# A change to a kernel

A Trainium2 kernel in raw Bass. Each change is traced through the code before it is run; then its result is given, and at the end why.

## The inputs

From the reference program:

~~~python
kernel_name = 'mk_adaln_ffn_d2_seqx_r4_2b4a86'
~~~

The reference program's inputs, by name, type and shape:

~~~text
x: float32 [2, 1024, 256]
fside_16xSxS_0: float32 [16, 1024, 1024]
cond_64: float32 [2, 64]
mask_BxS_bk0: bool [2, 1024]
L0_cond_g_in: float32 [256]
L0_cond_null_attn_bias: float32 [16]
L0_cond_Wq: float32 [256, 1024]
L0_cond_Wkv: float32 [256, 128]
L0_cond_Wo: float32 [1024, 256]
L0_cond_g_out: float32 [256]
L0_ffn_norm_weight: float32 [256]
L0_ffn_router_weight: float32 [16, 256]
L0_ffn_router_bias: float32 [16]
L0_ffn_fc1_weight: float32 [16, 1024, 256]
L0_ffn_fc1_bias: float32 [16, 1024]
L0_ffn_fc2_weight: float32 [16, 256, 1024]
L0_ffn_fc2_bias: float32 [16, 256]
L1_cond_wt: float32 [8, 256]
L1_cond_wg: float32 [8, 64]
L1_cond_w_gate: float32 [8, 256, 128]
L1_cond_w_up: float32 [8, 256, 128]
L1_cond_w_down: float32 [8, 128, 256]
L1_cond_sw_gate: float32 [256, 256]
L1_cond_sw_up: float32 [256, 256]
L1_cond_sw_down: float32 [256, 256]
L1_ffn_w_router: float32 [256, 8]
L1_ffn_w1: float32 [8, 256, 1024]
L1_ffn_b1: float32 [8, 1024]
L1_ffn_w2: float32 [8, 1024, 256]
L1_ffn_b2: float32 [8, 256]
~~~

## The kernel

This version passes the check below. Parts that the changes do not touch are left out, as marked.

~~~python
from contextlib import ExitStack
import concourse.bass as bass
from concourse import mybir
P = 128
F32 = mybir.dt.float32
I32 = mybir.dt.int32
U32 = mybir.dt.uint32
U8 = mybir.dt.uint8
F32R = mybir.dt.float32r
HIGH = -4096
ALU = mybir.AluOpType
ACT = mybir.ActivationFunctionType
AX = mybir.AxisListType.X
ds = bass.ds
B, N, D = 2, 1024, 256
KD = D // P
T = B * N // P
QT = N // P
H, DH = 16, 64
# ... lines 20 to 22 left out
E1, M1 = 8, 128
# ... lines 24 to 38 left out
def bcast(ap, n):
    return ap.unsqueeze(2).to_broadcast([ap.shape[0], ap.shape[1], n])
def repeat(ap, n):
    return ap.unsqueeze(1).to_broadcast([ap.shape[0], n, ap.shape[1]])
def done(n):
    return n + 1
def moe_kernel(nc, x, bias, cond, condT, mask, g_in, null_bias, wq, wkv, wo, g_out, norm_w, rw, rb,
               w1, b1, w2, b2, wt, wg, wgate, wup, wdown, wr, v1, c1, v2, c2, out, upto="end"):
    with ExitStack() as ctx:
        def sem(name):
            return ctx.enter_context(nc.semaphore(name))
        def sb(name, shape, dt=F32, into=ctx):
            return into.enter_context(nc.sbuf_tensor(name, shape, dt))
        def ps(name, shape, into):
            return into.enter_context(nc.psum_tensor(name, shape, F32))
# ... lines 54 to 59 left out
        x_sb = sb("x_sb", [P, T, D])
        ident = sb("ident", [P, P])
# ... lines 62 to 93 left out
        lg_all = sb("lg", [P, T + 1, E0], into=mid)
        LT_all = sb("LT", [E0, B * N + P], into=mid)
        lg, LT = lg_all[:, 0:T], LT_all[:, 0:B * N]
# ... lines 97 to 194 left out
        with ExitStack() as ph:
# ... lines 196 to 223 left out
            pt, pk, pv, pn = [pS[:, n] for n in range(4)]
# ... lines 225 to 252 left out
                def link(ins):
                    steps[0] += 1
                    ins.then_inc(moments, 1)
                    dve.wait_ge(moments, steps[0])
# ... lines 257 to 278 left out
            def keys_values_act(act):
# ... lines 280 to 285 left out
                for half in range(2):
                    rows = slice(half * DH, (half + 1) * DH)
# ... lines 288 to 322 left out
            with nc.Block() as block:
# ... lines 324 to 360 left out
                def _(pe):
# ... lines 362 to 366 left out
                    def route(n):
# ... lines 368 to 441 left out
                def _(act):
                    keys_values_act(act)
                    last = act.alloc_register("act_last")
# ... lines 445 to 451 left out
                    def rows_out(n, to, rows):
                        act.wait_ge(f_step, n * FSTEP + FSTEP)
                        act.dma_start(to, rows).then_inc(row_out, 16)
                    def dead_rows_out(n):
                        with act.If(n < 1):
                            act.wait_ge(f_step, FSTEP)
                            act.dma_start(table[0:B * N, 0:D].rearrange("(t p) d -> p t d", p=P),
                                          repeat(row[:], T)).then_inc(dead_rows, 16)
                    def dead_logits(n):
                        with act.If(n < 1):
                            act.wait_ge(lt_kept, 1)
                            act.activation(lg[:], repeat(lg_all[:, T], T), ACT.Copy).then_inc(dead_kept, 1)
                            act.wait_ge(q_done, done(1))
                            act.activation(LT[:].rearrange("e (t p) -> e t p", p=P), repeat(LT_all[:, B * N:], T),
                                           ACT.Copy).then_inc(dead_kept, 1)
                    def queries(b, qt, nq):
                        root(nq, 9)
                        act.wait_ge(q_proj, nq + 1)
                        for g in range(2):
                            act.activation(qT[:, 4 * g:4 * g + 4].rearrange("p c q -> p (c q)"), pT[:, g], ACT.Copy,
                                           scale=DH ** -0.5).then_inc(q_ready, 1)
                        root(nq, 22)
                        dead_rows_out(nq)
                    def keys(b, qt, kt, nq, nk):
# ... lines 476 to 480 left out
                        def keep(g):
                            act.wait_ge(t_done, nk * 4 + g + 1)
                            if g >= 2:
                                act.wait_ge(pv_done, done(nk * 4 + g - 1))
                            act.activation(PT[:, g % 2].rearrange("p h q -> p (h q)"), pT[:, g % 2], ACT.Copy).then_inc(pt_ready, 1)
# ... lines 486 to 491 left out
                    def after(b, qt, nq, nk):
                        columns(nq)
                        act.wait_ge(ot_done, nq * 2 + 4)
                        act.activation(OT[:, FC // 2:FC].rearrange("p c q -> p (c q)"), pT[:, 1], ACT.Copy).then_inc(ot_high, 1)
# ... lines 496 to 509 left out
                def _(dve):
                    keys_values_dve(dve)
                    def moments_of(at, rows):
                        dve.bn_stats(st6[:], rows).then_inc(f_step, 1)
                        dve.wait_ge(f_step, at + 1)
                        dve.tensor_tensor(mv[:, 1:2], st6[:, 1:2], st6[:, 4:5], ALU.add).then_inc(f_step, 1)
                        dve.tensor_tensor(mv[:, 2:3], st6[:, 1:2], st6[:, 4:5], ALU.subtract).then_inc(f_step, 1)
                        dve.tensor_tensor(mv[:, 4:5], st6[:, 2:3], st6[:, 5:6], ALU.add).then_inc(f_step, 1)
                        dve.wait_ge(f_step, at + 4)
                        dve.tensor_scalar(mv[:, 0:1], mv[:, 1:2], 0.5, None, ALU.mult).then_inc(f_step, 1)
                        dve.tensor_tensor(mv[:, 3:4], mv[:, 2:3], mv[:, 2:3], ALU.mult).then_inc(f_step, 1)
                        dve.tensor_scalar(mv[:, 5:6], mv[:, 4:5], 1.0 / D, EPS, ALU.mult, ALU.add).then_inc(f_step, 1)
                        dve.wait_ge(f_step, at + 7)
                    last = dve.alloc_register("dve_last")
                    dve.reg_mov(last, T)
                    def turned(n):
                        dve.wait_ge(ot_done, 2 * n + 1)
                        dve.tensor_copy(OT[:, 0:FC // 2].rearrange("p c q -> p (c q)"), pT[:, 0]).then_inc(ot_ready, 1)
                    def norms(n, heads_done):
                        at = n * FSTEP
                        dve.wait_ge(o_proj, heads_done)
                        dve.tensor_copy(yr[:], pO[:, 0, 0:D]).then_inc(f_step, 1)
                        dve.wait_ge(f_step, at + 1)
                        moments_of(at + 1, yr[:])
                        dve.scalar_tensor_tensor(mv[:, 5:6], mv[:, 3:4], 0.25, mv[:, 5:6], ALU.mult, ALU.add).then_inc(f_step, 1)
                        dve.wait_ge(f_root, n * 2 + 1)
                        dve.reciprocal(mv[:, 7:8], mv[:, 6:7]).then_inc(f_step, 1)
                        dve.wait_ge(f_step, at + 10)
                        dve.tensor_scalar(yr[:], yr[:], mv[:, 0:1], mv[:, 7:8], ALU.subtract, ALU.mult).then_inc(f_step, 1)
                        dve.wait_ge(f_step, at + 11)
                        dve.tensor_tensor(yr[:], yr[:], go_b[:], ALU.mult).then_inc(f_step, 1)
                        dve.wait_ge(f_step, at + 12)
                        moments_of(at + 12, yr[:])
                        dve.tensor_tensor(mv[:, 4:5], mv[:, 0:1], mv[:, 0:1], ALU.mult).then_inc(f_step, 1)
                        dve.scalar_tensor_tensor(mv[:, 5:6], mv[:, 3:4], 0.25, mv[:, 5:6], ALU.mult, ALU.add).then_inc(f_step, 1)
                        dve.wait_ge(f_step, at + 21)
                        dve.tensor_tensor(mv[:, 5:6], mv[:, 5:6], mv[:, 4:5], ALU.add).then_inc(f_step, 1)
                        dve.wait_ge(f_root, n * 2 + 2)
                        dve.reciprocal(mv[:, 7:8], mv[:, 6:7]).then_inc(f_step, 1)
                        dve.wait_ge(f_step, at + 23)
                        dve.wait_ge(row_out, done(n * 16))
                        dve.scalar_tensor_tensor(row[:], yr[:], mv[:, 7:8], nw_b[:], ALU.mult, ALU.mult).then_inc(f_step, 1)
                    def router(n):
                        dve.wait_ge(lg_done, n + 1)
                        dve.tensor_tensor(lgr[:], pS[:, 1, 0:E0], rb_b[:], ALU.add).then_inc(lg_row, 1)
                    def keep(n):
                        tile = dve.snap(last)
                        dve.wait_ge(lg_row, n + 1)
                        dve.tensor_scalar(lg_all[:, ds(tile, 1)].rearrange("p a e -> p (a e)"), lgr[:], 1.0, None,
                                          ALU.mult).then_inc(lt_kept, 1)
                        dve.wait_ge(lt_done, n + 1)
                        dve.tensor_scalar(LT_all[:, ds(tile * P, P)], pS[0:E0, 2, 0:P], 1.0, None,
                                          ALU.mult).then_inc(q_done, 1)
# ... lines 563 to 621 left out
                    def after(b, qt, nq, nk):
# ... lines 623 to 626 left out
                        dve.tensor_tensor(O[:], O[:], bcast(st[:, RL], DH), ALU.mult).then_inc(o_ready, 1)
# ... lines 628 to 641 left out
        with ExitStack() as picked:
            b1_sb = sb("b1_sb", [P, E0, FC], into=picked)
            b2_sb = sb("b2_sb", [P, E0, D], into=picked)
            with ExitStack() as ph:
# ... lines 646 to 669 left out
                soft, soft_exp, gates_out, step, e_in, chunk_in, lists_in, pe_step, c_step = [
                    sem(n) for n in ("soft", "soft_exp", "gates_out", "pick_step", "e_in", "chunk_in", "lists_in",
# ... lines 672 to 674 left out
                with nc.Block() as block:
                    @block.sync
                    def _(sp):
# ... lines 678 to 681 left out
                        sp.dma_start(table[0:B * N, D:ROW].rearrange("(t p) e -> p t e", p=P), lg[:]).then_inc(gates_out, 16)
# ... lines 683 to 708 left out
                    def _(dve):
                        dve.tensor_reduce(top[:, 0], lg[:], AX, ALU.max).then_inc(soft, 1)
                        dve.wait_ge(soft, 1)
                        dve.tensor_tensor(lg[:], lg[:], bcast(top[:, 0], E0), ALU.subtract).then_inc(soft, 1)
                        dve.wait_ge(soft_exp, 1)
                        dve.tensor_reduce(top[:, 0], lg[:], AX, ALU.add).then_inc(soft, 1)
# ... lines 715 to 717 left out
                        dve.tensor_tensor(lg[:], lg[:], bcast(top[:, 1], E0), ALU.mult).then_inc(soft, 1)
# ... lines 719 to 722 left out
                        def link(ins):
                            put(ins)
                            dve.wait_ge(step, steps[0])
# ... lines 726 to 787 left out
                    def _(act):
                        act.wait_ge(soft, 2)
                        act.activation(lg[:], lg[:], ACT.Exp).then_inc(soft_exp, 1)
                    @block.tensor
                    def _(pe):
# ... lines 793 to 804 left out
                        pe.transpose(pv[:, 2 * P:3 * P], place[:, 1], ident[:]).then_inc(pe_step, 1)
# ... lines 806 to 818 left out
            def expert_phase(tag, src, width, dst, out_width, gidx, sidx, gates, from_row, b1t, b2t, w1t, w2t,
                             experts, act_fn, counts):
                with ExitStack() as ph:
# ... lines 822 to 831 left out
                    (gathered, turned, xt_ready, fc1_done, gelu_done, fc2_done, y_read, yg_ready, scattered, gi_set,
                     si_set, spare_set) = [sem(f"{tag}_{n}") for n in names]
# ... lines 834 to 854 left out
                    with nc.Block() as block:
# ... lines 856 to 868 left out
                        def _(pool):
                            def gather(j, n):
                                pool.tensor_copy(gi[:], gidx[:, ds(j, 1)] if not isinstance(j, int) else gidx[:, j:j + 1]).then_inc(gi_set, 1)
# ... lines 872 to 877 left out
                            pool.wait_ge(turned, 1)
# ... lines 879 to 881 left out
                            def body(j, e, u):
                                pool.wait_ge(turned, j + 2)
# ... lines 884 to 897 left out
                        def _(pe):
                            def turn(j):
# ... lines 900 to 902 left out
                                ins.then_inc(turned, 1)
# ... lines 904 to 922 left out
                        def _(act):
                            def body(j, e, u):
                                act.wait_ge(fc2_done, done(j))
                                for c in range(FC):
                                    if c % 4 == 0:
                                        act.wait_ge(fc1_done, j * 2 + c // 4 + 1)
                                    act.activation(hT[:, c], pH[:, c // 4, (c % 4) * P:(c % 4 + 1) * P], act_fn,
                                                   bias=b1t[:, ds(e, 1), c]).then_inc(gelu_done, 1)
                            per_block(act, "act", body)
                        @block.vector
                        def _(dve):
                            def column(j):
                                dve.wait_ge(turned, j + 1)
# ... lines 936 to 943 left out
                            def body(j, e, u):
# ... lines 945 to 951 left out
                                gate = gates[:, ds(j, 1)]
# ... lines 953 to 958 left out
            expert_phase("m", table[0:B * N, :], ROW, acc0, D + 1, idx, idx, gtab, True, b1_sb, b2_sb, w1, w2,
# ... lines 960 to 965 left out
        lg = sb("lg2", [P, T, E1], into=late)
        oh = sb("oh", [P, 2, T, E1], into=late)
        best2 = sb("best2", [P, 2, T], into=late)
        red = sb("red", [P, 2, T], into=late)
        scr = sb("scr", [P, T, E1], into=late)
        rev = sb("rev", [P, E1], into=late)
        c1_sb = sb("c1_sb", [P, E1, FC], into=late)
        c2_sb = sb("c2_sb", [P, E1, KD], into=late)
        dense = ctx.enter_context(ExitStack())
        xc = sb("xc", [P, T, D], into=dense)
# ... lines 976 to 982 stand in the diff
            link_exp()
            link(dve.tensor_reduce(red[:, 0], lg[:], AX, ALU.add))
            link(dve.reciprocal(red[:, 1], red[:, 0]))
            link(dve.tensor_tensor(lg[:], lg[:], bcast(red[:, 1], E1), ALU.mult))
        def top_two(dve, link):
            for n in range(2):
                link(dve.tensor_reduce(best2[:, n], lg[:], AX, ALU.max))
                link(dve.tensor_tensor(scr[:], lg[:], bcast(best2[:, n], E1), ALU.is_equal))
                link(dve.tensor_tensor(scr[:], scr[:], repeat(rev[:], T), ALU.mult))
                link(dve.tensor_reduce(red[:, 0], scr[:], AX, ALU.max))
# ... lines 993 to 999 stand in the diff
        TC = CH // P
        GW = 2 * KD * M1 + D
        cw = sb("cw", [P, 2, GW], into=dense)
        cw_in = [sem(f"cw_in{u}") for u in range(2)]
        def load_gated(eng, e, u):
            one = ds(e, 1)
            eng.dma_start(cw[:, u, 0:KD * M1].rearrange("p (k m) -> p k m", k=KD),
                          wgate[one].rearrange("a (k p) m -> p (a k) m", p=P)).then_inc(cw_in[u], 16)
            eng.dma_start(cw[:, u, KD * M1:2 * KD * M1].rearrange("p (k m) -> p k m", k=KD),
# ... lines 1009 to 1086 stand in the diff
            f_in, f_step, cond_done, cond_kept, f_exp = [
                sem(f"f_{n}") for n in ("in", "step", "cond_done", "cond_kept", "exp")]
            cparts = sb("cparts", [P, 2, 2, GW], F32R, into=ph)
            spent = sums[:].rearrange("p t d -> p (t d)")
            half = TC * (D + 1)
            hid = spent[:, 0:2 * CH].rearrange("p (u n) -> p u n", u=2)
            ga = spent[:, half:half + CH]
# ... lines 1094 to 1100 stand in the diff
                                        "hid_ready", "hi_ready", "lo_ready", "down_done", "acc_done")]
            def all_steps(eng, body):
                def pair(r, peeled):
                    for u in range(2):
                        for c in range(NCH):
                            body(2 * r + u, (2 * r + u) * NCH + c, u, c, peeled and u == 1)
                pair(0, False)
                with eng.Fori(1, EG // 2 - 1) as r:
                    pair(r, False)
                pair(EG // 2 - 1, True)
            def gated_sync(sp):
                for u in range(RING):
                    load_expert(sp, v1, v2, u, u)
                with sp.Fori(0, EG // 2 - 1) as r:
                    for u in range(2):
                        sp.wait_ge(w_split, 2 * r + u + 1)
                        load_gated(sp, 2 * r + u + 2, u)
                sp.wait_ge(result_set, 16)
            def rest_of_weights(pool, e, u):
                pool.wait_ge(w_kept, e + 1)
                pool.tensor_tensor(cparts[:, u, 1], cw[:, u], cparts[:, u, 0], ALU.subtract).then_inc(w_split, 1)
            def gated_pool(pool):
                def body(e, s, u, c, last):
                    if c == 1 and not last:
# ... lines 1125 to 1127 left out
                    pool.tensor_tensor(hidl[:, c % 2], hid[:, c % 2], hidh[:, c % 2], ALU.subtract).then_inc(lo_ready, 1)
                rest_of_weights(pool, 0, 0)
                all_steps(pool, body)
            def gated_tensor(pe):
                def up(u, c):
                    chunk = slice(c * CH, (c + 1) * CH)
                    for n, pp in enumerate((pG, pU)):
                        for k in range(KD):
                            at = slice((n * KD + k) * M1, (n * KD + k + 1) * M1)
                            for wn, xn in ((0, 1), (1, 0), (0, 0)):
# ... lines 1138 to 1157 stand in the diff
                        for hn, wn in ((hidl, 0), (hidh, 1), (hidh, 0)):
                            ins = pe.matmul(pY[:, c % 2, j // 2, (j % 2) * D:(j % 2 + 1) * D], hn[:, c % 2, j * P:(j + 1) * P],
                                            cparts[:, u, wn, 2 * KD * M1:GW], start=(hn is hidl), stop=(hn is hidh and wn == 0))
                    ins.then_inc(down_done, 1)
                all_steps(pe, body)
            def gated_scalar(act):
                def keep(u, e, arrived):
                    act.wait_ge(cw_in[u], arrived)
                    act.activation(cparts[:, u, 0], cw[:, u], ACT.Copy).then_inc(w_kept, 1)
                def body(e, s, u, c, last):
# ... lines 1168 to 1184 stand in the diff
                    dve.wait_ge(lk_ready, s + 1)
                    if not isinstance(s, int) or s >= 2:
# ... lines 1187 to 1193 stand in the diff
                    dve.wait_ge(down_done, s + 3)
                    dve.wait_ge(acc_done, done(s + 1))
                    for j in range(4):
                        t = 4 * c + j
                        ins = dve.scalar_tensor_tensor(xc[:, t], pY[:, c % 2, j // 2, (j % 2) * D:(j % 2 + 1) * D],
                                                       W[:, t, ds(e, 1)], xc[:, t], ALU.mult, ALU.add)
                    ins.then_inc(acc_done, 1)
                    if isinstance(s, int):
                        gates(s)
                all_steps(dve, body)
            with nc.Block() as block:
                @block.sync
# ... lines 1206 to 1225 stand in the diff
                    sp.dma_start(ytab.rearrange("(t p) d -> p t d", p=P), xc[:]).then_inc(y_out, 16)
                    sp.wait_ge(y_out, 16)
                @block.gpsimd
# ... lines 1229 to 1234 stand in the diff
                @block.vector
                def _(dve):
                    steps = [0]
                    def link(ins):
# ... lines 1239 to 1249 stand in the diff
                        link(dve.tensor_tensor(den[:, 0, ts], den[:, 0, ts], sums[:, ts, D], ALU.add))
# ... lines 1251 to 1272 stand in the diff
                        if s in (1, 3):
                            n = s // 2
                            link(dve.tensor_reduce(best2[:, n], lg[:], AX, ALU.max))
                            link(dve.tensor_tensor(scr[:], lg[:], bcast(best2[:, n], E1), ALU.is_equal))
                            link(dve.tensor_tensor(scr[:], scr[:], repeat(rev[:], T), ALU.mult))
                        if s in (2, 4):
                            n = s // 2 - 1
                            link(dve.tensor_reduce(red[:, 0], scr[:], AX, ALU.max))
                            link(dve.tensor_tensor(oh[:, n], scr[:], bcast(red[:, 0], E1), ALU.is_equal))
                            if n == 0:
                                link(dve.scalar_tensor_tensor(lg[:], oh[:, 0], -4.0, lg[:], ALU.mult, ALU.add))
                        if s == 5:
                            link(dve.tensor_tensor(red[:, 0], best2[:, 0], best2[:, 1], ALU.add))
                            link(dve.tensor_scalar(red[:, 0], red[:, 0], 1e-20, None, ALU.add))
                            link(dve.reciprocal(red[:, 1], red[:, 0]))
                            for n in range(2):
                                link(dve.tensor_tensor(best2[:, n], best2[:, n], red[:, 1], ALU.mult))
                        if s == 6:
# ... lines 1291 to 1327 stand in the diff
        w1h = sb("w1h", [P, 2, KD, F0], F32R, into=late)
        w1l = sb("w1l", [P, 2, KD, F0], F32R, into=late)
        w2h = sb("w2h", [P, 2, FC, D], F32R, into=late)
        w2l = sb("w2l", [P, 2, FC, D], F32R, into=late)
        w_hi, w_lo = sem("w_hi"), sem("w_lo")
        W_ROUND = E0 // RING
        def keep_high(act, e):
            act.wait_ge(w_in[e % RING], 32 * (W_ROUND + 1 + e // RING))
            act.activation(w1h[:, e % 2].rearrange("p k f -> p (k f)"),
                           w1_sb[:, e % RING].rearrange("p k f -> p (k f)"), ACT.Copy).then_inc(w_hi, 1)
            act.activation(w2h[:, e % 2].rearrange("p c d -> p (c d)"),
                           w2_sb[:, e % RING].rearrange("p c d -> p (c d)"), ACT.Copy).then_inc(w_hi, 1)
        def low_first(eng, e, n):
            eng.wait_ge(w_hi, 2 * n + 1)
            eng.tensor_tensor(w1l[:, e % 2].rearrange("p k f -> p (k f)"), w1_sb[:, e % RING].rearrange("p k f -> p (k f)"),
                              w1h[:, e % 2].rearrange("p k f -> p (k f)"), ALU.subtract).then_inc(w_lo, 1)
        def low_second(eng, e, n):
            eng.wait_ge(w_hi, 2 * n + 2)
            eng.tensor_tensor(w2l[:, e % 2].rearrange("p c d -> p (c d)"), w2_sb[:, e % RING].rearrange("p c d -> p (c d)"),
                              w2h[:, e % 2].rearrange("p c d -> p (c d)"), ALU.subtract).then_inc(w_lo, 1)
# ... lines 1348 to 1352 left out
        with ExitStack() as ph:
            before = sb("before", [P, P], into=ph)
# ... lines 1355 to 1361 left out
            at = sb("at", [P, 2, T], into=ph)
# ... lines 1363 to 1371 left out
            (h_const, h_step, h_exp, counted, a_ready, a_used) = [sem(f"h_{n}") for n in (
                "const", "step", "exp", "counted", "a_ready", "a_used")]
            m_ready = sem("h_m_ready")
            b_ready = sem("h_b_ready")
            g_ready = sem("h_g_ready")
            with nc.Block() as block:
# ... lines 1378 to 1398 left out
                    def link(ins):
                        steps[0] += 1
                        ins.then_inc(h_step, 1)
                        dve.wait_ge(h_step, steps[0])
# ... lines 1403 to 1450 left out
                def _(act):
                    act.wait_ge(h_step, 2)
                    act.activation(lg[:], lg[:], ACT.Exp).then_inc(h_exp, 1)
# ... lines 1454 to 1461 left out
                def _(pe):
# ... lines 1463 to 1466 left out
                    for t in range(T):
                        if t % TC == 0:
                            pe.wait_ge(a_ready, 2 * (t // TC) + 2)
                            pe.wait_ge(g_ready, 2 * (t // TC) + 2)
# ... lines 1471 to 1476 left out
        with ExitStack() as ph:
# ... lines 1478 to 1490 left out
            (gathered, turned, xh_ready, x_ready, fc1_done, gelu_done, hh_ready, h_ready, fc2_done, y_biased, y_turned,
             yg_ready, scattered, gi_set, si_set, y_zero) = [sem(f"n_{n}") for n in (
# ... lines 1493 to 1506 left out
            with nc.Block() as block:
# ... lines 1508 to 1516 left out
                def _(pool):
# ... lines 1518 to 1538 left out
                    pool.wait_ge(turned, 1)
                    pool.wait_ge(gathered, 16 * NSUB)
                    gather(1)
                    def body(j, e, first):
                        scatter(j)
                        pool.wait_ge(turned, j + 2)
# ... lines 1545 to 1552 left out
                def _(pe):
                    def turn(j):
# ... lines 1555 to 1559 left out
                        ins.then_inc(turned, 1)
# ... lines 1561 to 1599 left out
                def _(act):
                    def columns(j):
                        act.wait_ge(turned, j + 1)
                        act.activation(xh[:], pX[:, :, 0:WIDE], ACT.Copy).then_inc(xh_ready, 1)
                    columns(0)
                    def body(j, e, first):
                        for c in range(FC):
                            act.wait_ge(fc1_done, j * FC + c + 1)
                            act.activation(h[:, c], pH[:, c % 4, 0:WIDE], ACT.Gelu_apprx_tanh,
                                           bias=c1_sb[:, e, c:c + 1]).then_inc(gelu_done, 1)
# ... lines 1610 to 1615 left out
                def _(dve):
                    def columns(j):
                        dve.wait_ge(xh_ready, j + 1)
                        dve.tensor_tensor(xl[:], pX[:, :, 0:WIDE], xh[:], ALU.subtract).then_inc(x_ready, 1)
# ... lines 1620 to 1628 left out
                    def body(j, e, first):
                        for p in range(FC // 2):
# ... lines 1631 to 1636 left out
                            dve.tensor_tensor(hl[:, two], h[:, two], hh[:, two], ALU.subtract).then_inc(h_ready, 1)
# ... lines 1638 to 1682 left out
~~~

## The check

Each version is built for the chip and then run in the instruction-level simulator with its race detector on. The run must end, and the outputs must be finite and agree with the reference within bounds. A version can fail by a data race, a semaphore race, a deadlock, NaN or inf, wrong values, a read of memory that it has not written, or a refusal by the build. The simulator fills memory that was never written with NaN and refuses most reads of bytes that still belong to an earlier tile.

## Change 1, to the kernel above

~~~diff
--- before.py
+++ after.py
@@ -976,7 +976,6 @@
         late_const = sem("late_const")
         c_late = sem("c_late")
         result_set = sem("result_set")
-        x_split, x_kept = sem("x_split"), sem("x_kept")
         def softmax(dve, link, link_exp):
             link(dve.tensor_reduce(red[:, 0], lg[:], AX, ALU.max))
             link(dve.tensor_tensor(lg[:], lg[:], bcast(red[:, 0], E1), ALU.subtract))
@@ -993,7 +992,6 @@
                 link(dve.tensor_tensor(oh[:, n], scr[:], bcast(red[:, 0], E1), ALU.is_equal))
                 if n == 0:
                     link(dve.scalar_tensor_tensor(lg[:], oh[:, 0], -4.0, lg[:], ALU.mult, ALU.add))
-        x1T = sb("x1T", [P, KD, B * N], into=dense)
         xparts = sb("xparts", [P, 2, KD, B * N], F32R, into=dense)
         NCH, CH = 4, 512
         STEPS = EG * NCH
@@ -1009,78 +1007,73 @@
                           wup[one].rearrange("a (k p) m -> p (a k) m", p=P)).then_inc(cw_in[u], 16)
             eng.dma_start(cw[:, u, 2 * KD * M1:GW], wdown[one].rearrange("a p d -> p (a d)")).then_inc(cw_in[u], 16)
         class Logits:
-            def __init__(self, tag, ph, rows, router, banks, cond_bias=None, shared=None):
-                self.rows, self.router, self.cond_bias = rows, router, cond_bias
-                self.lT = shared.lT if shared else sb(tag + "lT", [E1, 2, CH], into=ph)
-                self.pt = shared.pt if shared else ps(tag + "pt", [P, 2, KD, 512], ph)
-                self.pl, self.pb = banks[:, 0:2], banks[:, 2]
-                self.row_ready, self.turned, self.low_ready, self.high_ready, self.lg_done, self.lt_ready, self.back = [
-                    sem(tag + n) for n in ("row_ready", "turned", "low_ready", "high_ready", "lg_done", "lt_ready", "back")]
+            def __init__(self, tag, rows, router, router_low, places, banks, lT, cond_bias=None):
+                self.rows, self.router, self.router_low, self.cond_bias, self.lT = rows, router, router_low, cond_bias, lT
+                self.places, self.pl, self.pb = places, banks[:, 0:2], banks[:, 2]
+                self.turned, self.high, self.low, self.lg_done, self.lt_ready, self.back, self.taken = [
+                    sem(tag + n) for n in ("turned", "high", "low", "lg_done", "lt_ready", "back", "taken")]
+            def pe_turn(self, pe, c):
+                for k in range(KD):
+                    for i in range(TC):
+                        ins = pe.transpose(self.places[c][:, k, i * P:(i + 1) * P],
+                                           self.rows[:, TC * c + i, k * P:(k + 1) * P], ident[:])
+                ins.then_inc(self.turned, 1)
+            def act_high(self, act, c):
+                at = slice(CH * c, CH * c + CH)
+                act.wait_ge(self.turned, c + 1)
+                act.activation(xparts[:, 0, :, at], self.places[c], ACT.Copy).then_inc(self.high, 1)
+            def dve_low(self, dve, c):
+                at = slice(CH * c, CH * c + CH)
+                dve.wait_ge(self.high, c + 1)
+                dve.tensor_tensor(xparts[:, 1, :, at], self.places[c], xparts[:, 0, :, at], ALU.subtract).then_inc(self.low, 1)
             def pe_logits(self, pe, c):
-                pe.wait_ge(self.low_ready, c + 1)
-                pe.wait_ge(self.high_ready, c + 1)
-                for k in range(KD):
-                    ins = pe.matmul(self.pl[0:E1, c % 2], self.router[:, k], x1T[:, k, c * CH:(c + 1) * CH],
-                                    start=(k == 0), stop=(k == KD - 1))
+                pe.wait_ge(self.router_low, 1)
+                pe.wait_ge(self.low, c + 1)
+                if c >= 2:
+                    pe.wait_ge(self.lt_ready, c - 1)
+                at = slice(CH * c, CH * c + CH)
+                for n in range(2):
+                    for k in range(KD):
+                        ins = pe.matmul(self.pl[0:2 * E1, c % 2], self.router[:, k], xparts[:, n, k, at],
+                                        start=(n == 0 and k == 0), stop=(n == 1 and k == KD - 1))
                 ins.then_inc(self.lg_done, 1)
+            def act_keep(self, act, c):
+                act.wait_ge(self.lg_done, c + 1)
+                if c >= 2:
+                    act.wait_ge(self.back, c - 1)
+                bias = 0.0 if self.cond_bias is None else self.cond_bias[:, c * CH // N:c * CH // N + 1]
+                act.activation(self.lT[:, c % 2], self.pl[0:2 * E1, c % 2], ACT.Identity, bias=bias).then_inc(self.lt_ready, 1)
             def pe_back(self, pe, c):
                 pe.wait_ge(self.lt_ready, c + 1)
                 for i in range(TC):
                     t = TC * c + i
-                    ins = pe.transpose(self.pb[:, t * E1:(t + 1) * E1], self.lT[:, c % 2, i * P:(i + 1) * P],
-                                       ident[0:E1, 0:E1])
+                    ins = pe.transpose(self.pb[:, t * 2 * E1:(t + 1) * 2 * E1], self.lT[:, c % 2, i * P:(i + 1) * P],
+                                       ident[0:2 * E1, 0:2 * E1])
                 ins.then_inc(self.back, 1)
-            def tensor(self, pe, rows_are, logits_may, back_may):
-                for c in range(NCH):
-                    rows_are(c)
-                    if c >= 2:
-                        pe.wait_ge(self.low_ready, c - 1)
-                        pe.wait_ge(self.high_ready, c - 1)
-                    for k in range(KD):
-                        for i in range(TC):
-                            ins = pe.transpose(self.pt[:, c % 2, k, i * P:(i + 1) * P],
-                                               self.rows[:, TC * c + i, k * P:(k + 1) * P], ident[:])
-                        ins.then_inc(self.turned, 1)
-                    if c == 1:
-                        logits_may()
-                    if c >= 1:
-                        self.pe_logits(pe, c - 1)
-                    if c == 2:
-                        back_may()
-                    if c >= 2:
-                        self.pe_back(pe, c - 2)
-                self.pe_logits(pe, NCH - 1)
-                self.pe_back(pe, NCH - 2)
-                self.pe_back(pe, NCH - 1)
-            def scalar(self, act, between=None):
-                def keep(c):
-                    act.wait_ge(self.lg_done, c + 1)
-                    if c >= 2:
-                        act.wait_ge(self.back, c - 1)
-                    bias = 0.0 if self.cond_bias is None else self.cond_bias[:, c * CH // N:c * CH // N + 1]
-                    act.activation(self.lT[:, c % 2], self.pl[0:E1, c % 2], ACT.Identity, bias=bias).then_inc(self.lt_ready, 1)
-                for c in range(NCH):
-                    act.wait_ge(self.turned, 2 * c + 1)
-                    act.activation(x1T[:, 0, c * CH:(c + 1) * CH], self.pt[:, c % 2, 0], ACT.Copy).then_inc(self.low_ready, 1)
-                    if c >= 1:
-                        keep(c - 1)
-                    if between:
-                        between(c)
-                keep(NCH - 1)
-            def vector_half(self, dve, c):
-                dve.wait_ge(self.turned, 2 * c + 2)
-                dve.tensor_copy(x1T[:, 1, c * CH:(c + 1) * CH], self.pt[:, c % 2, 1]).then_inc(self.high_ready, 1)
+            def dve_logits(self, dve):
+                both = self.pb[:, 0:T * 2 * E1].rearrange("p (t n e) -> p t n e", n=2, e=E1)
+                dve.wait_ge(self.back, NCH)
+                dve.tensor_copy(lg[:], both[:, :, 0]).then_inc(self.taken, 1)
+                dve.wait_ge(self.taken, 1)
+                return dve.tensor_tensor(lg[:], lg[:], both[:, :, 1], ALU.add)
         with ExitStack() as ph:
             sums = sb("sums", [P, T, D + 1], into=ph)
             den = sb("den", [P, 2, T], into=ph)
             wt_sb = sb("wt_sb", [P, KD, E1], into=ph)
-            wg_sb = sb("wg_sb", [DH, E1], into=ph)
+            wg_sb = sb("wg_sb", [DH, 2 * E1], into=ph)
             cT = sb("cT", [DH, B], into=ph)
-            cond_bias = sb("cond_bias", [E1, B], into=ph)
+            cond_bias = sb("cond_bias", [2 * E1, B], into=ph)
             low_banks = ps("low_banks", [P, 4, 512], ph)
-            route = Logits("f_", ph, x_sb, wt_sb, low_banks, cond_bias)
+            turned_in = ps("turned_in", [P, 2, KD, 512], ph)
             wr_sb = sb("wr_sb", [P, KD, E1], into=ph)
-            second = Logits("h_", ph, xc, wr_sb, low_banks, None, route)
+            routers = sb("routers", [P, 2, KD, 2 * E1], F32R, into=ph)
+            lT = sb("lT", [2 * E1, 2, CH], into=ph)
+            wt_low, wr_low = sem("f_wt_low"), sem("f_wr_low")
+            halves_at = [turned_in[:, c] for c in range(2)]
+            route = Logits("f_", x_sb, routers[:, 0], wt_low, halves_at + [low_banks[:, 0:2], low_banks[:, 2:4]],
+                           low_banks, lT, cond_bias)
+            second = Logits("h_", xc, routers[:, 1], wr_low, 2 * halves_at, low_banks, lT)
+            row_ready, router_high, lg_kept, wr_in = sem("f_row_ready"), sem("f_router_high"), sem("f_lg_kept"), sem("f_wr_in")
             y_out = sem("y_out")
             pc = low_banks[:, 3]
             sums_in = [sem(f"f_sums_in{c}") for c in range(NCH)]
@@ -1094,7 +1087,7 @@
             lk = spent[:, half + CH:half + 2 * CH]
             hidh = sb("hidh", [P, 2, CH], F32R, into=ph)
             hidl = sb("hidl", [P, 2, CH], F32R, into=ph)
-            pG, pU = route.pt[:, :, 0], route.pt[:, :, 1]
+            pG, pU = turned_in[:, :, 0], turned_in[:, :, 1]
             pY = low_banks[:].rearrange("p (a b) n -> p a b n", a=2)
             w_kept, w_split, up_done, ga_ready, lk_ready, hid_ready, hi_ready, lo_ready, down_done, acc_done = [
                 sem(f"d_{n}") for n in ("w_kept", "w_split", "up_done", "ga_ready", "lk_ready",
@@ -1138,20 +1131,43 @@
                                 ins = pe.matmul(pp[:, c % 2], cparts[:, u, wn, at], xparts[:, xn, k, chunk],
                                                 start=(k == 0 and (wn, xn) == (0, 1)), stop=(k == KD - 1 and (wn, xn) == (0, 0)))
                     ins.then_inc(up_done, 1)
+                def rows_are(c):
+                    pe.wait_ge(row_ready, TC * c + TC)
+                for c in range(2):
+                    rows_are(c)
+                    route.pe_turn(pe, c)
                 pe.wait_ge(w_kept, 1)
                 pe.wait_ge(w_split, 1)
-                for c in range(2):
-                    pe.wait_ge(x_split, c + 1)
-                    pe.wait_ge(x_kept, c + 1)
-                    up(0, c)
-                pe.wait_ge(x_split, NCH)
-                pe.wait_ge(x_kept, NCH)
+                pe.wait_ge(route.low, 1)
+                up(0, 0)
+                rows_are(2)
+                route.pe_turn(pe, 2)
+                pe.wait_ge(route.low, 2)
+                up(0, 1)
+                rows_are(3)
+                pe.wait_ge(cond_kept, 1)
+                route.pe_turn(pe, 3)
                 def body(e, s, u, c, last):
                     if not (last and c >= NCH - 2):
                         if c == NCH - 2:
                             pe.wait_ge(w_split, e + 2)
+                        if isinstance(s, int) and s < 2:
+                            pe.wait_ge(route.low, s + 3)
                         pe.wait_ge(hid_ready, s + 1)
                         up(u if c < NCH - 2 else 1 - u, (c + 2) % NCH)
+                    if isinstance(s, int) and s == 0:
+                        pe.wait_ge(route.low, 3)
+                        for n in range(NCH):
+                            route.pe_logits(pe, n)
+                            if n >= 1:
+                                pe.wait_ge(route.low, NCH)
+                                route.pe_back(pe, n - 1)
+                        route.pe_back(pe, NCH - 1)
+                    if isinstance(s, int) and s == 1:
+                        pe.wait_ge(lg_kept, 1)
+                    if last and c == NCH - 1:
+                        pe.wait_ge(acc_done, done(STEPS - NCH + 1))
+                        second.pe_turn(pe, 0)
                     pe.wait_ge(lo_ready, s + 1)
                     pe.wait_ge(acc_done, done(s))
                     for j in range(4):
@@ -1168,17 +1184,22 @@
                     act.wait_ge(up_done, s + 1)
                     act.wait_ge(lk_ready, s)
                     act.activation(ga[:], pG[:, c % 2], ACT.Copy).then_inc(ga_ready, 1)
+                    opening = isinstance(s, int) and s < 2
+                    if opening:
+                        route.act_high(act, s + 2)
                     if c == 1 and not last:
                         act.wait_ge(down_done, done(s))
                         keep(1 - u, e + 1, (s - (u * NCH + c)) * 6 + (48 if u == 0 else 96))
                     act.wait_ge(hid_ready, s + 1)
                     act.wait_ge(down_done, done(s))
                     act.activation(hidh[:, c % 2], hid[:, c % 2], ACT.Copy).then_inc(hi_ready, 1)
-                    if isinstance(s, int) and s == 0:
-                        act.wait_ge(f_step, 3 * NCH + 3)
+                    if isinstance(s, int) and s == 1:
+                        for n in range(NCH):
+                            route.act_keep(act, n)
+                        act.wait_ge(f_step, 3 * NCH + 2)
                         act.activation(lg[:], lg[:], ACT.Exp, scale=0.5).then_inc(f_exp, 1)
                 all_steps(act, body)
-            def gated_vector(dve, gates):
+            def gated_vector(dve, gates, link):
                 def hidden(s, at):
                     dve.wait_ge(ga_ready, s + 1)
                     dve.scalar_tensor_tensor(lk[:], ga[:], 0.01, ga[:], ALU.mult, ALU.max).then_inc(lk_ready, 1)
@@ -1187,7 +1208,13 @@
                         dve.wait_ge(lo_ready, s - 1)
                     dve.tensor_tensor(hid[:, at], lk[:], pU[:, at], ALU.mult).then_inc(hid_ready, 1)
                 hidden(0, 0)
+                route.dve_low(dve, 2)
                 hidden(1, 1)
+                route.dve_low(dve, 3)
+                route.dve_logits(dve).then_inc(lg_kept, 1)
+                dve.wait_ge(lg_kept, 1)
+                link(dve.tensor_reduce(red[:, 0], lg[:], AX, ALU.max))
+                link(dve.tensor_tensor(lg[:], lg[:], bcast(red[:, 0], E1), ALU.subtract))
                 def body(e, s, u, c, last):
                     if not (last and c >= NCH - 2):
                         hidden(s + 2, c % 2)
@@ -1206,20 +1233,17 @@
                 def _(sp):
                     sp.sem_inc(acc_done, 1)
                     sp.sem_inc(down_done, 2)
-                    sp.dma_start(wt_sb[:], wt).then_inc(f_in, 16)
-                    sp.dma_start(wg_sb[:], wg).then_inc(f_in, 16)
-                    sp.dma_start(cT[:], condT).then_inc(f_in, 16)
-                    sp.dma_start(wr_sb[:], wr).then_inc(f_in, 16)
                     for c in range(NCH):
                         sp.dma_start(sums[:, TC * c:TC * c + TC],
                                      acc0[CH * c:CH * (c + 1), :].rearrange("(t p) d -> p t d", p=P)).then_inc(sums_in[c], 16)
+                    load_gated(sp, 1, 1)
+                    sp.dma_start(wr_sb[:], wr).then_inc(wr_in, 16)
                     sp.dma_start(c1_sb[:], c1).then_inc(c_late, 16)
                     sp.dma_start(c2_sb[:], c2).then_inc(c_late, 16)
-                    for u in range(2):
-                        load_gated(sp, u, u)
-                    sp.wait_ge(route.row_ready, T)
+                    sp.wait_ge(row_ready, T)
                     sp.dma_start(result.rearrange("(t p) d -> p t d", p=P), x_sb[:]).then_inc(result_set, 16)
-                    sp.wait_ge(f_in, 64)
+                    sp.wait_ge(f_in, 48)
+                    sp.wait_ge(wr_in, 16)
                     sp.wait_ge(c_late, 32)
                     gated_sync(sp)
                     sp.wait_ge(acc_done, done(STEPS + 1))
@@ -1229,6 +1253,7 @@
                 def _(pool):
                     pool.iota(rev[:], pattern=[[-1, E1]], base=E1, channel_multiplier=0,
                               allow_small_or_imprecise_dtypes=True).then_inc(late_const, 1)
+                    pool.memset(wg_sb[:, E1:2 * E1], 0.0).then_inc(late_const, 1)
                     pool.memset(W[:, :, 0:EG - E1], 1.0).then_inc(late_const, 1)
                     pool.memset(xc[:], 0.0).then_inc(acc_done, 1)
                     gated_pool(pool)
@@ -1239,11 +1264,7 @@
                         steps[0] += 1
                         ins.then_inc(f_step, 1)
                         dve.wait_ge(f_step, steps[0])
-                    def low_part(c):
-                        at = slice(CH * c, CH * c + CH)
-                        dve.wait_ge(x_kept, c + 1)
-                        dve.tensor_tensor(xparts[:, 1, :, at], x1T[:, :, at], xparts[:, 0, :, at], ALU.subtract).then_inc(x_split, 1)
-                    for c in range(NCH):
+                    def add_in(c):
                         ts = slice(TC * c, TC * c + TC)
                         dve.wait_ge(sums_in[c], 16)
                         link(dve.tensor_scalar(den[:, 0, ts], sums[:, ts, D], 0.0, None, ALU.is_le))
@@ -1251,22 +1272,24 @@
                         link(dve.reciprocal(den[:, 1, ts], den[:, 0, ts]))
                         for t in range(TC * c, TC * c + TC):
                             dve.scalar_tensor_tensor(x_sb[:, t], sums[:, t, 0:D], den[:, 1, t:t + 1], x_sb[:, t],
-                                                     ALU.mult, ALU.add).then_inc(route.row_ready, 1)
-                        if c >= 1:
-                            route.vector_half(dve, c - 1)
-                        if c >= 2:
-                            low_part(c - 2)
-                    route.vector_half(dve, NCH - 1)
-                    low_part(NCH - 2)
-                    low_part(NCH - 1)
-                    dve.wait_ge(route.back, NCH)
-                    link(dve.tensor_copy(lg[:].rearrange("p t e -> p (t e)"), route.pb[:, 0:T * E1]))
-                    link(dve.tensor_reduce(red[:, 0], lg[:], AX, ALU.max))
-                    link(dve.tensor_tensor(lg[:], lg[:], bcast(red[:, 0], E1), ALU.subtract))
+                                                     ALU.mult, ALU.add).then_inc(row_ready, 1)
+                    def router_parts(n, weights, low):
+                        dve.wait_ge(router_high, n + 1)
+                        dve.tensor_tensor(routers[:, n, :, E1:2 * E1], weights[:], routers[:, n, :, 0:E1],
+                                          ALU.subtract).then_inc(low, 1)
+                    add_in(0)
+                    add_in(1)
+                    route.dve_low(dve, 0)
+                    add_in(2)
+                    route.dve_low(dve, 1)
+                    add_in(3)
+                    dve.wait_ge(row_ready, T)
+                    router_parts(0, wt_sb, wt_low)
+                    router_parts(1, wr_sb, wr_low)
                     def gates(s):
                         if s == 0:
                             dve.wait_ge(f_exp, 1)
-                            dve.wait_ge(late_const, 2)
+                            dve.wait_ge(late_const, 3)
                             link(dve.tensor_reduce(red[:, 0], lg[:], AX, ALU.add))
                             link(dve.reciprocal(red[:, 1], red[:, 0]))
                             link(dve.tensor_tensor(lg[:], lg[:], bcast(red[:, 1], E1), ALU.mult))
@@ -1291,37 +1314,57 @@
                             link(dve.tensor_tensor(scr[:], oh[:, 0], bcast(best2[:, 0], E1), ALU.mult))
                             link(dve.tensor_tensor(lg[:], oh[:, 1], bcast(best2[:, 1], E1), ALU.mult))
                             link(dve.tensor_tensor(W[:, :, EG - E1:EG], scr[:], lg[:], ALU.add))
-                    gated_vector(dve, gates)
+                    gated_vector(dve, gates, link)
                     for c in range(NCH):
-                        second.vector_half(dve, c)
-                    dve.wait_ge(second.back, NCH)
-                    link(dve.tensor_copy(lg[:].rearrange("p t e -> p (t e)"), second.pb[:, 0:T * E1]))
+                        second.dve_low(dve, c)
+                    link(second.dve_logits(dve))
                 @block.scalar
                 def _(act):
+                    act.dma_start(wt_sb[:], wt).then_inc(f_in, 16)
+                    act.dma_start(wg_sb[:, 0:E1], wg).then_inc(f_in, 16)
+                    act.dma_start(cT[:], condT).then_inc(f_in, 16)
+                    load_gated(act, 0, 0)
                     act.wait_ge(cond_done, 1)
-                    act.activation(cond_bias[:], pc[0:E1, 0:B], ACT.Copy).then_inc(cond_kept, 1)
+                    act.activation(cond_bias[:], pc[0:2 * E1, 0:B], ACT.Copy).then_inc(cond_kept, 1)
                     act.wait_ge(cond_kept, 1)
-                    def keep_high(c):
-                        at = slice(CH * c, CH * c + CH)
-                        act.wait_ge(route.low_ready, c + 1)
-                        act.wait_ge(route.high_ready, c + 1)
-                        act.activation(xparts[:, 0, :, at], x1T[:, :, at], ACT.Copy).then_inc(x_kept, 1)
                     act.wait_ge(cw_in[0], 48)
                     act.activation(cparts[:, 0, 0], cw[:, 0], ACT.Copy).then_inc(w_kept, 1)
-                    route.scalar(act, lambda c: keep_high(c - 1) if c >= 1 else None)
-                    keep_high(NCH - 1)
+                    for c in range(2):
+                        route.act_high(act, c)
+                    act.wait_ge(f_in, 48)
+                    act.wait_ge(wr_in, 16)
+                    for n, weights in enumerate((wt_sb, wr_sb)):
+                        act.activation(routers[:, n, :, 0:E1], weights[:], ACT.Copy).then_inc(router_high, 1)
                     gated_scalar(act)
-                    second.scalar(act)
+                    for c in range(NCH):
+                        second.act_high(act, c)
+                        if c >= 1:
+                            second.act_keep(act, c - 1)
+                    second.act_keep(act, NCH - 1)
                 @block.tensor
                 def _(pe):
-                    pe.wait_ge(f_in, 64)
-                    pe.matmul(pc[0:E1, 0:B], wg_sb[:], cT[:], start=True, stop=True).then_inc(cond_done, 1)
-                    route.tensor(pe, lambda c: pe.wait_ge(route.row_ready, TC * c + TC), lambda: None, lambda: None)
+                    pe.wait_ge(f_in, 48)
+                    pe.wait_ge(late_const, 3)
+                    pe.matmul(pc[0:2 * E1, 0:B], wg_sb[:], cT[:], start=True, stop=True).then_inc(cond_done, 1)
                     gated_tensor(pe)
                     def sums_are(s):
                         pe.wait_ge(acc_done, done(s + 2))
-                    second.tensor(pe, lambda c: sums_are(STEPS - NCH + c), lambda: sums_are(STEPS - 2),
-                                  lambda: sums_are(STEPS - 1))
+                    sums_are(STEPS - NCH + 1)
+                    second.pe_turn(pe, 1)
+                    sums_are(STEPS - 2)
+                    second.pe_logits(pe, 0)
+                    pe.wait_ge(second.low, 1)
+                    second.pe_turn(pe, 2)
+                    second.pe_logits(pe, 1)
+                    sums_are(STEPS - 1)
+                    second.pe_back(pe, 0)
+                    pe.wait_ge(second.low, 2)
+                    second.pe_turn(pe, 3)
+                    second.pe_logits(pe, 2)
+                    second.pe_back(pe, 1)
+                    second.pe_logits(pe, 3)
+                    second.pe_back(pe, 2)
+                    second.pe_back(pe, 3)
         if upto == "y":
             return
         dense.close()
~~~

### Trace

**Step 1. Hunks in order.**
- `x_split`, `x_kept` and `x1T` go.
- `Logits` is rewritten. `places` are the PSUM homes of turned rows, with semaphores `turned, high, low, lg_done, lt_ready, back, taken`. The logits are 16 rows wide, from a high and a low router half.
- Allocations: `wg_sb` [64,16], `cond_bias` [16,2], `turned_in` (4 banks), `routers` F32R, shared `lT`, six more semaphores.
- `pG, pU` view `turned_in`.
- Tensor: turns 0..3 are interleaved with `up`. Route logits and backs move to s == 0, an `lg_kept` wait to s == 1, and `second.pe_turn(pe, 0)` into the last step.
- Scalar: `act_high(s + 2)` at s = 0 and 1; four `act_keep` and the Exp at s == 1.
- Vector: `dve_low` 2 and 3 sit between the hidden steps, then `dve_logits` and two links.
- Sync: small loads and expert 0 move to the scalar queue.
- Pool: one more memset, so `late_const` reaches 3.
- Vector opening: `add_in`, `router_parts`. Scalar and tensor endings: unrolled `second`.

**Step 2. Names, shapes, space.** `low_banks` 4 banks plus `turned_in` 4 banks make 8. SBUF loses `x1T` (2*2048*4 = 16384 bytes) and gains `routers` (256 bytes) and crumbs. Semaphores rise by four: 16 before (two classes of 7, plus 2), 20 now. The core has 256, of which some are reserved; the full list is left out. `xparts` and `routers` are F32R, written as F32R by `activation` and `tensor_tensor`. The logits matmul takes K=128, 16 columns, N=512, which is one bank. `dve_low` and `dve_logits` each have one PSUM tensor input, as VectorE requires.

**Step 3. Conditioning.** Who fills `wg_sb[:, 8:16]`? `pool.memset(wg_sb[:, E1:2 * E1], 0.0)`, the second of three increments. PE waits for `late_const` 3 and `f_in` 48, both full totals. The result pc[0:16,0:2] is in bank 3. ACT copies it, so rows 8..15 of the bias are 0 and the bias enters once. The later sum of both halves gives (wh+wl)(xh+xl)+bias.

**Step 4. Opening on PE.** `rows_are(0)` waits for 4 and turn 0 fills turned_in[:,0]; `rows_are(1)` waits for 8 and turn 1 fills turned_in[:,1]. `up(0, 0)` overwrites turned_in[:,0] after `route.low` 1, when DVE has read it; DVE itself waited for `high` 1, ACT's read. Turn 2 goes to banks 0,1, unused so far. `up(0, 1)` follows `low` 2. Turn 3 writes banks 2,3, where pc lives; `pe.wait_ge(cond_kept, 1)` closes that.

**Step 5. Does ACT overwrite sums too early?** `ga` lies in `sums` at columns 1028..1539, rows t = 4 and 5. ACT writes it after `up_done` 1, while DVE may still be in `add_in(3)`. PE had waited for `row_ready` 8 before `up(0, 0)`, so chunk 1 has been read. `lk` ends at column 2052, below chunk 2 at 2056. `hid` and `lk` are written by DVE after `dve.wait_ge(row_ready, T)`. The overlay holds.

**Step 6. Can the opening deadlock?** PE at s=0 waits for `low` 3 and `hid_ready` 1, runs `up(0,2)`, then logits 0 and 1, then `low` 4 and `lt_ready` 1. The latter comes only from ACT's s=1.
- ACT s=0: `up_done` 1, `act_high(2)` on `turned` 3, `hid_ready` 1, `down_done` 1 (sync gave 2).
- ACT s=1: `up_done` 2 (already issued before the body), `lk_ready` 1, `act_high(3)` on `turned` 4. `done(1)` = 2 is met by the initial 2; keep waits for cw_in[1] at (1-1)*6+48 = 48, and sync loads expert 1. `hid_ready` 2 comes from `hidden(1, 1)` after `ga_ready` 2. Then `act_keep(0)`.
- DVE: hidden 0, low 2 (`high` 3), hidden 1, low 3 (`high` 4), then `back` 4.

Nothing in this chain asks for PE's first down matmul. PE order is logits 0, 1, back 0, logits 2 (`lt_ready` 1), back 1, logits 3 (`lt_ready` 2), backs 2, 3. ACT keep 2 needs `back` 1 and keep 3 needs `back` 2. All are supplied in order.

**Step 7. Banks in that stretch.** Logits 0 and 1 write banks 0,1, formerly place 2; `low` 3 covers both readers. Backs write bank 2, formerly place 3; `low` 4 covers it. Columns reach 16*16 = 256. The s=0 down matmuls write banks 0,1 after back 3, hence `lt_ready` 4, so ACT has read them. The s=1 down matmuls write banks 2,3 after `lg_kept` 1, set by the add that reads bank 2. No overlap remains.

**Step 8. The f_step constant.** The old count was 3*4+3, the three being copy, reduce and subtract. Now the copy and add use `taken` and `lg_kept`, leaving 12+2 = 14, matching `3 * NCH + 2`. The reduce follows a wait for `lg_kept`, and the add follows `taken` 1. Exp precedes gates(0), which waits for `f_exp` 1. DVE's hidden(2) needs ACT's s=2, after Exp; Exp needs only link 14, already before it.

**Step 9. Weights.** ACT issues expert 0, sync expert 1. Sync's next load onto `cw_in[0]` follows `w_split` 1, which follows `w_kept` 1 and thus 48. `e=1` asks for 96 on `cw_in[0]`: 48+48. Router low halves wait for `router_high`, which ACT gives after `f_in` 48 and `wr_in` 16.

**Step 10. Early second turn.** The value of `acc_done` after step s is s+3. Chunk 0 of the last expert is step STEPS-4, value STEPS-1. The new wait is `done(STEPS - NCH + 1)` = STEPS-2, one short. Is that a race on xc[:,0:4]? PE passed `pe.wait_ge(acc_done, done(s))` at s = STEPS-2, which is STEPS-1. The earlier PE wait supplies the missing count, so the read is ordered. The target turned_in[:,0] was last read by ACT and DVE at step STEPS-2; PE waited there for `lo_ready` STEPS-1, behind `hi_ready` and `hid_ready`. This closes as well.

**Step 11. The rest of second.** Turn 1 waits for value STEPS, step STEPS-3. Logits 0 into bank 0 follow STEPS+1, so step STEPS-2 has left banks 0,1. Turns 2 and 3 wait for `second.low` 1 and 2. Back 0 into bank 2 follows STEPS+2. ACT high 0 overwrites `xparts` after its own `up_done` STEPS. ACT runs high 0, high 1, keep 0, high 2, keep 1, high 3, keep 2, keep 3. PE's back 0 needs keep 0, logits 2 needs low 3, back 1 precedes logits 3, and keep 3 needs `back` 2. No cycle. `lT` is free, since ACT's Exp wait follows route `back` 4.

**Step 12. Weighing.** No fault is found in the printed lines. The riskiest new access is the turn of xc chunk 0 in the last step, whose own wait is one short; it is closed by `pe.wait_ge(acc_done, done(s))` at s = STEPS-2. Residual doubt lies in the unseen semaphore total and in Pool's left-out lines at c == 1. The forecast is a pass.

Verdict before the run: it passes the check (chance of passing: 87 in 100).

### Result

The version passed the check. It also gave the right result on a Trainium2 chip.

## Why change 1 passed

A near version failed with a semaphore race:

~~~text
SemaphoreRace: PE (I-3940) waits for semaphore $213 f_in >= 48, which can be met by Activation (I-3685) (incremented it to 16), Activation (I-3686) (incremented it to 32), Activation (I-3687) (incremented it to 48) and also by Activation (I-3686) (incremented it to 32), Activation (I-3687) (incremented it to 48), SP (I-2896) (incremented it to 64): on hardware the wait may pass after either.
~~~

From that version to this one:

~~~diff
--- before.py
+++ after.py
@@ -1074,5 +1074,5 @@
                            low_banks, lT, cond_bias)
             second = Logits("h_", xc, routers[:, 1], wr_low, 2 * halves_at, low_banks, lT)
-            row_ready, router_high, lg_kept = sem("f_row_ready"), sem("f_router_high"), sem("f_lg_kept")
+            row_ready, router_high, lg_kept, wr_in = sem("f_row_ready"), sem("f_router_high"), sem("f_lg_kept"), sem("f_wr_in")
             y_out = sem("y_out")
             pc = low_banks[:, 3]
@@ -1238,10 +1238,11 @@
                                      acc0[CH * c:CH * (c + 1), :].rearrange("(t p) d -> p t d", p=P)).then_inc(sums_in[c], 16)
                     load_gated(sp, 1, 1)
-                    sp.dma_start(wr_sb[:], wr).then_inc(f_in, 16)
+                    sp.dma_start(wr_sb[:], wr).then_inc(wr_in, 16)
                     sp.dma_start(c1_sb[:], c1).then_inc(c_late, 16)
                     sp.dma_start(c2_sb[:], c2).then_inc(c_late, 16)
                     sp.wait_ge(row_ready, T)
                     sp.dma_start(result.rearrange("(t p) d -> p t d", p=P), x_sb[:]).then_inc(result_set, 16)
-                    sp.wait_ge(f_in, 64)
+                    sp.wait_ge(f_in, 48)
+                    sp.wait_ge(wr_in, 16)
                     sp.wait_ge(c_late, 32)
                     gated_sync(sp)
@@ -1331,5 +1332,6 @@
                     for c in range(2):
                         route.act_high(act, c)
-                    act.wait_ge(f_in, 64)
+                    act.wait_ge(f_in, 48)
+                    act.wait_ge(wr_in, 16)
                     for n, weights in enumerate((wt_sb, wr_sb)):
                         act.activation(routers[:, n, :, 0:E1], weights[:], ACT.Copy).then_inc(router_high, 1)
~~~

The easiest place to break was PE's `pe.wait_ge(f_in, 48)` ahead of the conditioning matmul, which reads `wg_sb` and `cT`. Three loads on the scalar queue raise `f_in` by 16 each (`wt_sb`, `wg_sb[:, 0:E1]`, `cT`), so 48 is their full total. The load of `wr_sb` runs from sync and now counts on its own semaphore: `sp.dma_start(wr_sb[:], wr).then_inc(wr_in, 16)`.

In the near version that load raised `f_in` too, giving four increments from two queues with no order between them. The message shows the wait for 48 met by Activation I-3685, I-3686 and I-3687, or by I-3686, I-3687 and SP I-2896. In the second set I-3685 is missing, likely the load of `wt_sb`, the first in the printed order. Its waits for 64 became a wait for 48 plus one on `wr_in`, both full totals.

The deciding rule comes from the message: a wait below the total must not be reachable by different sets of increments. The DMA page agrees that DMAs in flight on one semaphore can fill each other's count and that queues do not order completion. A chip run of the near version is not shown; the passing version was right on a chip.

The bank and buffer overlaps hold through `row_ready`, `route.low`, `second.low`, `cond_kept`, `lt_ready`, `lg_kept` and PE's earlier `lo_ready` and `acc_done` waits, among others.

The trace in hindsight. The forecast was right. Step 3 closed the point the near version broke, calling `f_in` 48 and `late_const` 3 "both full totals", and step 9 paired `f_in` 48 with `wr_in` 16 before the router halves. It did not say that a fourth increment on `f_in`, ordered neither after the wait nor after the other three, would undo this. Recounts agree: semaphores 16 to 20, `f_step` 12 + 2 = 14, and the last expert's chunk 0 at `acc_done` STEPS-1 against a wait of STEPS-2, covered by `done(s)` at s = STEPS-2. Step 1 is loose where it says that the small loads move to the scalar queue: `wt_sb`, `wg_sb` and `cT` move, while `wr_sb`, `c1_sb` and `c2_sb` stay on sync. Step 12's doubts rested on left-out lines, the semaphore total and Pool's lines at c == 1; the pass settles both for the build and the simulator.

To carry over. When a change moves loads onto different queues, list every increment of each shared semaphore and check that each wait on a semaphore raised by DMAs asks for the total of all increments that can have been issued by then, leaving out those ordered after the increments it counts; a load that an intermediate wait does not need, and that is ordered neither after that wait nor after the increments it counts, should count on its own semaphore.
